# Graph network layers with a Laplacian eigenbasis found by multisection

A Trainium2 kernel in raw Bass, and a series of changes to it. Each change is traced through the code, then its result is given.

The kernel builds a graph Laplacian, reduces it to tridiagonal form with reflectors, searches its eigenvalues, recovers eigenvectors as a basis, and runs four network layers over `X`. Each stage gives each engine that it uses its own instruction queue, and explicit semaphores order the queues. `layer0_stage` takes 16 matrices per iteration in two streams of eight: PE fills three PSUM banks per stream, ACT applies the activation functions, DVE normalises and combines, and `Steps` numbers each list's increments. Beside it, `Multisection` runs 4 rounds of 8 chunks, in which DVE evaluates 16 polynomials per chunk into `poly`, and Pool turns them into `sign` and sums agreements of neighbouring signs into `count`. `chunk_ready`, `counted` and `narrowed` tie DVE's polynomials to Pool's counts.

## The inputs

The reference program's inputs, by name, type and shape:

~~~text
x: float32 [128, 128, 128]
adj: float32 [128, 128]
L0_gnn_Wg0: float32 [128, 128]
L0_gnn_bg0: float32 [128]
L0_gnn_Wg1: float32 [128, 128]
L0_gnn_bg1: float32 [128]
L0_gnn_Wih: float32 [4, 512, 128]
L0_gnn_Whh: float32 [4, 512, 128]
L0_gnn_bih: float32 [4, 512]
L0_gnn_bhh: float32 [4, 512]
L1_gnn_W1: float32 [128, 128]
L1_gnn_b1: float32 [128]
L1_gnn_W2: float32 [128, 128]
L1_gnn_b2: float32 [128]
L2_gnn_W1: float32 [256, 128]
L2_gnn_b1: float32 [256]
L2_gnn_g1: float32 [256]
L2_gnn_be1: float32 [256]
L2_gnn_W2: float32 [128, 256]
L2_gnn_b2: float32 [128]
L2_gnn_g2: float32 [128]
L2_gnn_be2: float32 [128]
L3_gnn_W1: float32 [128, 256]
L3_gnn_W2: float32 [256, 512]
L3_gnn_W3: float32 [512, 128]
~~~

## The kernel

This version passes the check below. Parts that the changes do not touch are left out, as marked.

~~~python
from contextlib import ExitStack
import concourse.bass as bass
from concourse import mybir
P = 128
ALU = mybir.AluOpType
ACT = mybir.ActivationFunctionType
F32 = mybir.dt.float32
AX_X = mybir.AxisListType.X
ds = bass.ds
class Tools:
    def __init__(self, nc, ctx, stage):
        self.nc, self.ctx, self.stage = nc, ctx, stage
    def sb(self, name, shape, dt=F32):
        return self.ctx.enter_context(self.nc.sbuf_tensor(f"{self.stage}_{name}", shape, dt))
    def psum(self, name, shape):
        return self.ctx.enter_context(self.nc.psum_tensor(f"{self.stage}_{name}", shape, F32))
    def sem(self, name):
        return self.ctx.enter_context(self.nc.semaphore(f"{self.stage}_{name}"))
def constants(nc, keep):
    t = Tools(nc, keep, "constant")
    c = {
        "ident": t.sb("ident", [P, P]),
# ... lines 23 to 27 left out
def graph_stage(nc, c, keep, load):
# ... lines 29 to 31 left out
    with ExitStack() as ctx:
# ... lines 33 to 48 left out
        def _(sp):
            sp.dma_start(g["adj"][:], load["adj"]).then_inc(loaded, 16)
            sp.dma_start(g["adjT"][:], load["adjT"]).then_inc(loaded, 16)
            sp.dma_start(b0[:], load["bg0"].rearrange("(p a) -> p a", a=1)).then_inc(loaded, 16)
        @block.gpsimd
        def _(pool):
            nc.gpsimd.memset(c["ident"][:], 0.0).then_inc(ones_set, 1)
            nc.gpsimd.memset(c["neg_half"][:], -0.5).then_inc(ones_set, 1)
            nc.gpsimd.memset(c["ones"][:], 1.0).then_inc(ones_set, 1)
            nc.gpsimd.memset(c["half"][:], 0.5).then_inc(ones_set, 1)
            pool.wait_ge(ones_set, 1)
            nc.gpsimd.affine_select(out=c["ident"][:], in_=c["ident"][:], compare_op=ALU.not_equal, fill=1.0,
                                    base=0, pattern=[[-1, P]], channel_multiplier=1).then_inc(ident_set, 1)
            pool.wait_ge(degrees, 1)
            pool.wait_ge(ones_set, 4)
            nc.gpsimd.tensor_tensor(small[:, 8:10], small[:, 6:8], c["neg_half"][:, 0:2], ALU.pow).then_inc(pooled, 1)
        @block.tensor
        def _(pe):
            pe.wait_ge(diag_ready, 1)
            for n in range(2):
                mm = nc.tensor.matmul(ps[:, 0, n * P:(n + 1) * P], c["ones"][:], diag_scale[:, n, :], start=True, stop=True)
            mm.then_inc(rows_ready, 1)
            mm = nc.tensor.matmul(ps[:, 1, 0:P], c["ones"][:], g["adjT"][:], start=True, stop=True)
            mm.then_inc(rows_ready, 1)
        @block.vector
        def _(dve):
            n_links = [0]
            def link(ins):
                n_links[0] += 1
                ins.then_inc(chain, 1)
                dve.wait_ge(chain, n_links[0])
            dve.wait_ge(loaded, 48)
# ... lines 81 to 88 left out
            link(nc.vector.tensor_scalar(small[:, 6:7], small[:, 4:5], 1e-37, None, ALU.max))
            nc.vector.tensor_scalar(small[:, 7:8], small[:, 4:5], 1.0, None, ALU.add).then_inc(degrees, 1)
            link(nc.vector.tensor_tensor(sums[:], g["adj"][:], g["adjT"][:], ALU.add))
            link(nc.vector.tensor_scalar(sums[:], sums[:], -0.5, None, ALU.mult))
# ... lines 93 to 97 left out
            link(nc.vector.tensor_scalar(diag_scale[:, 0, :], c["ident"][:], small[:, 10:11], None, ALU.mult))
            nc.vector.tensor_scalar(diag_scale[:, 1, :], c["ident"][:], small[:, 9:10], None, ALU.mult).then_inc(diag_ready, 1)
            dve.wait_ge(rows_ready, 1)
            link(nc.vector.scalar_tensor_tensor(g["lap"][:], g["lap"][:], small[:, 10:11], ps[:, 0, 0:P], ALU.mult, ALU.mult))
# ... lines 102 to 105 left out
GRID = 32
ROUNDS = 4
CHUNK = 16
INTERVAL = 4.0
CHUNKS = P // CHUNK
# ... lines 111 to 119 left out
def reduction_stage(nc, c, lap, qT):
    with ExitStack() as ctx:
# ... lines 122 to 151 left out
        STEPS = P - 2
        UNROLL = 3
        @block.gpsimd
        def _(pool):
            nc.gpsimd.memset(below[:], 1.0).then_inc(set_up, 1)
            nc.gpsimd.memset(unit[:, 0:P], 0.0).then_inc(set_up, 1)
            nc.gpsimd.memset(unit[:, P:P + 1], 1.0).then_inc(set_up, 1)
            nc.gpsimd.memset(unit[:, P + 1:], 0.0).then_inc(set_up, 1)
            nc.gpsimd.tensor_copy(spread[:, 2:], c["ident"][:]).then_inc(set_up, 1)
            pool.wait_ge(set_up, 5)
            nc.gpsimd.affine_select(out=below[:], in_=below[:], compare_op=ALU.is_gt, fill=0.0,
                                    base=0, pattern=[[-1, P]], channel_multiplier=1).then_inc(set_up, 1)
            nc.gpsimd.tensor_copy(spread[:, 1:2], c["ident"][:, 1:2]).then_inc(pick_ready, 1)
            with pool.Fori(0, STEPS - 1) as k:
                pool.wait_ge(spread_ready, k + 1)
                nc.gpsimd.tensor_copy(spread[:, 1:2], c["ident"][:, ds(k + 2, 1)]).then_inc(pick_ready, 1)
        @block.tensor
        def _(pe):
            MM = nc.tensor.matmul
            pe.wait_ge(set_up, 6)
            with pe.Fori(0, STEPS) as k:
                pe.wait_ge(column_ready, k + 1)
                pe.wait_ge(pick_ready, k + 1)
                MM(ps_x[:, 0:2 + P], xm.to_broadcast([P, P]), spread[:], start=True, stop=True).then_inc(spread_ready, 1)
                pe.wait_ge(reflector_ready, k + 1)
                MM(av_rows, v.to_broadcast([P, P]), lap[:], start=True, stop=True).then_inc(product_ready, 1)
                MM(av, lap[:], v, start=True, stop=True).then_inc(column_product_ready, 1)
                MM(ps_q, v.to_broadcast([P, P]), qT[:], start=True, stop=True).then_inc(q_product_ready, 1)
        @block.scalar
        def _(act):
            act.wait_ge(tiny_set, 1)
            for k in range(STEPS):
                act.wait_ge(spread_ready, k + 1)
                nc.scalar.activation(SG, al, ACT.Sign, bias=tiny[:, 0:1]).then_inc(sign_ready, 1)
                nc.scalar.activation(NR, n2, ACT.Sqrt).then_inc(norm_ready, 1)
        @block.vector
        def _(dve):
            V = nc.vector
# ... lines 190 to 193 left out
            LINKS = 16
            with dve.Fori(0, STEPS // UNROLL) as k3:
                for m in range(UNROLL):
                    k = k3 * UNROLL + m
                    n = [1]
                    def step(ins):
                        n[0] += 1
                        ins.then_inc(chain, 1)
                    def own(back=0):
                        dve.wait_ge(chain, k3 * (UNROLL * LINKS) + (m * LINKS + n[0] - back))
                    V.tensor_tensor(xm, lap[:, ds(k, 1)], below[:, ds(k, 1)], ALU.mult).then_inc(column_ready, 1)
# ... lines 205 to 241 left out
def bands_stage(nc, c, lap, T):
    with ExitStack() as ctx:
# ... lines 244 to 255 left out
        def _(pool):
            nc.gpsimd.memset(above[:], 0.0).then_inc(set_up, 1)
            pool.wait_ge(set_up, 1)
            nc.gpsimd.affine_select(out=above[:], in_=above[:], compare_op=ALU.not_equal, fill=1.0,
                                    base=1, pattern=[[-1, P]], channel_multiplier=1).then_inc(set_up, 1)
        @block.tensor
        def _(pe):
            pe.wait_ge(bands_ready, 1)
            nc.tensor.matmul(pr[:, 0, :], c["ones"][:], work[:], start=True, stop=True)
            nc.tensor.matmul(pr[:, 1, :], c["ones"][:], work2[:], start=True, stop=True).then_inc(rows_ready, 1)
        @block.vector
        def _(dve):
            n_links = [0]
            def link(ins):
                n_links[0] += 1
                ins.then_inc(chain, 1)
                dve.wait_ge(chain, n_links[0])
            V = nc.vector
# ... lines 274 to 296 left out
class Multisection:
# ... lines 298 to 315 left out
        self.chain = t.sem("chain")
    BEGIN, RESCALE, END = 3, 7, 6
    LINKS = BEGIN + 2 * P + (CHUNKS - 1) * RESCALE - CHUNKS + END
    def first(self, pool):
        G = self.nc.gpsimd
        G.memset(self.zero[:], 0.0).then_inc(self.set_up, 1)
        G.iota(self.index[:], pattern=[[0, 1]], base=-P, channel_multiplier=2,
               allow_small_or_imprecise_dtypes=True).then_inc(self.set_up, 1)
        G.iota(self.grid[:], pattern=[[1, GRID]], base=1, channel_multiplier=0,
               allow_small_or_imprecise_dtypes=True).then_inc(self.set_up, 1)
        G.memset(self.sign[:], 0.0).then_inc(self.counted, 2)
        G.memset(self.count[:], 0.0).then_inc(self.narrowed, 1)
        pool.wait_ge(self.set_up, 3)
    def count_chunk(self, pool, r, q):
        tt = self.nc.gpsimd.tensor_tensor
        number = r * CHUNKS + q
        pool.wait_ge(self.chunk_ready, number + 1)
        pool.wait_ge(self.counted, number + 2)
        tt(self.zero[:], self.zero[:], self.zero[:], ALU.mult)
        self.nc.gpsimd.tensor_scalar(self.sign[:], self.poly[:, q % 2, 1:CHUNK + 2, :], 0.0, 0.5, ALU.is_ge,
                                     ALU.subtract).then_inc(self.signs_ready, 1)
        pool.wait_ge(self.signs_ready, number + 1)
        if q == 0:
            pool.wait_ge(self.narrowed, r + 1)
        to = self.agree if q else self.count
        agree = tt(to[:], self.sign[:, 0:CHUNK, :], self.sign[:, 1:CHUNK + 1, :], ALU.mult)
        if q:
            agree.then_inc(self.agree_ready, 1)
            pool.wait_ge(self.agree_ready, r * (CHUNKS - 1) + q)
            agree = tt(self.count[:], self.count[:], self.agree[:], ALU.add)
        agree.then_inc(self.counted, 1)
    def link(self, dve, r, ins):
        self.n += 1
        ins.then_inc(self.chain, 1)
        dve.wait_ge(self.chain, r * self.LINKS + self.n)
    def begin_round(self, dve, r):
        V = self.nc.vector
        self.n = self.at = 0
        self.link(dve, r, V.tensor_scalar(self.points[:], self.grid[:], self.T.spacing[:], self.T.start[:],
                                          ALU.mult, ALU.add))
        dve.wait_ge(self.counted, r * CHUNKS + 1)
        self.link(dve, r, V.memset(self.poly[:, 0, 0, :], 0.0))
        self.link(dve, r, V.memset(self.poly[:, 0, 1, :], 1.0))
    def advance(self, dve, r, steps):
        stt, term = self.nc.vector.scalar_tensor_tensor, self.term
        for _ in range(steps):
# ... lines 362 to 368 left out
            if self.at % CHUNK:
                self.link(dve, r, ins)
                continue
            ins.then_inc(self.chunk_ready, 1)
            dve.wait_ge(self.chunk_ready, r * CHUNKS + q + 1)
            if q < CHUNKS - 1:
                self.rescale(dve, r, q)
    def rescale(self, dve, r, q):
# ... lines 377 to 383 left out
        self.link(dve, r, V.reciprocal(term[:], term[:]))
        dve.wait_ge(self.counted, r * CHUNKS + q + 2)
        self.link(dve, r, V.tensor_tensor(following[:, 0, :], before, term[:], ALU.mult))
        self.link(dve, r, V.tensor_tensor(following[:, 1, :], last, term[:], ALU.mult))
    def end_round(self, dve, r):
        V, term, number = self.nc.vector, self.term, self.number
        dve.wait_ge(self.counted, (r + 1) * CHUNKS + 2)
        self.link(dve, r, V.tensor_reduce(term[:], self.count[:].rearrange("p i f -> p f i"), AX_X, ALU.add))
        self.link(dve, r, V.tensor_scalar(term[:], term[:], 4.0, self.index[:], ALU.mult, ALU.is_le))
# ... lines 393 to 395 left out
        self.link(dve, r, V.tensor_scalar(self.T.spacing[:], self.T.spacing[:], 1.0 / (GRID + 1), None, ALU.mult))
        V.memset(number[:], 0.0).then_inc(self.narrowed, 1)
        assert self.n == self.LINKS and self.at == P, (self.n, self.LINKS)
def vectors_stage(nc, c, T, basis, basisT):
    with ExitStack() as ctx:
# ... lines 401 to 408 left out
        X = t.sb("shifted_diagonals", [P, P, 2])
        D = t.sb("pivots", [P, P, 2])
        R = t.sb("pivot_reciprocals", [P, P, 2])
        pair = t.sb("pair", [P, 2])
        Zt = t.sb("vectorsT", [P, P])
        Z = t.sb("vectors", [P, P])
# ... lines 415 to 425 left out
        W, LAM, CNT, GM, GK, NN, RN, COR, SGN, TOL, DMAX = (s[:, i:i + 1] for i in range(11))
# ... lines 427 to 429 left out
        def _(pool):
            for n, w in enumerate((1.0, 8.0, 1.0, 64.0, 1.0, 8.0, 1.0)):
                nc.gpsimd.memset(weights[:, n:n + 1], w).then_inc(set_up, 1)
            pool.wait_ge(norm2_ready, 1)
            nc.gpsimd.tensor_tensor(RN, NN, c["neg_half"][:, 0:1], ALU.pow).then_inc(root_ready, 1)
        @block.tensor
        def _(pe):
            pe.wait_ge(zt_ready, 1)
            nc.tensor.transpose(pz, Zt[:], c["ident"][:]).then_inc(z_ready, 1)
            pe.wait_ge(z_copied, 1)
            nc.tensor.matmul(pu[:, 0, :], qT[:], Z[:], start=True, stop=True)
            nc.tensor.matmul(pu[:, 1, :], Z[:], qT[:], start=True, stop=True).then_inc(u_ready, 1)
        @block.vector
        def _(dve):
            n_links = [0]
            def link(ins):
                n_links[0] += 1
                ins.then_inc(chain, 1)
                dve.wait_ge(chain, n_links[0])
            V = nc.vector
# ... lines 450 to 459 left out
            LINKS_PASS = BEFORE2 + (P - 1) * 3 + AFTER2
            with dve.Fori(0, 2) as w:
                n = [0]
                def link_pass(ins):
                    n[0] += 1
                    ins.then_inc(chain, 1)
                    dve.wait_ge(chain, w * LINKS_PASS + base2 + n[0])
                link_pass(V.tensor_scalar(X[:], dd[:], LAM, 1e-30, ALU.subtract, ALU.add))
# ... lines 468 to 496 left out
            n_links[0] = base2 + 2 * LINKS_PASS
            V.tensor_scalar(DMAX, dB[:, 0:1], 1.0, None, ALU.mult).then_inc(norm2_ready, 1)
            dve.wait_ge(root_ready, 1)
            link(V.tensor_scalar(Zt[:], Zt[:], RN, None, ALU.mult))
            CUTS = P // 16 - 1
# ... lines 502 to 519 left out
            link(V.tensor_scalar(SGN, SGN, 1.0, None, ALU.subtract))
            V.tensor_scalar(Zt[:], Zt[:], SGN, None, ALU.mult).then_inc(zt_ready, 1)
            dve.wait_ge(z_ready, 1)
            V.tensor_copy(Z[:], pz).then_inc(z_copied, 1)
# ... lines 524 to 526 left out
class Steps:
    def __init__(self, sem, names):
        self.sem, self.names = sem, list(names)
        self.n, self.emitted = len(self.names), 0
        assert len(set(self.names)) == self.n
    def done(self, ins, name):
        assert self.names[self.emitted % self.n] == name, (self.names[self.emitted % self.n], name)
        self.emitted += 1
        ins.then_inc(self.sem, 1)
    def after(self, i, name):
        return (i + 1) * self.n + self.names.index(name) + 1
    def after_last(self, i, name):
        return i * self.n + self.names.index(name) + 1
GROUP = 8
HALF = GROUP // 2
S = range(2)
BANKS = 3
ITERATIONS = P // (GROUP * len(S))
EPS = 1e-5
def raise_all(nc, credit, steps):
    with nc.Block() as block:
        @block.gpsimd
        def _(pool):
            for n, st in enumerate(steps):
                nc.gpsimd.memset(credit[:, n:n + 1], 0.0).then_inc(st.sem, st.n)
def wait_for_bank(pe, i, tiles, name, readers):
    k = tiles.names.index(name)
    if k >= BANKS:
        steps, step = readers[tiles.names[k - BANKS]]
        pe.wait_ge(steps.sem, steps.after(i, step))
    else:
        last = max(n for n in range(tiles.n) if n % BANKS == k % BANKS)
        steps, step = readers[tiles.names[last]]
        pe.wait_ge(steps.sem, steps.after_last(i, step))
NORM_DVE = ("sum", "mean", "centre", "square_sum", "variance", "normed")
def norm_piece(nc, dve, i, name, s, x, out, squares, stat, combined, activated, rooted, tag=""):
    V, stat, out, combined = nc.vector, stat[s], out[s], combined[s]
    def own(name):
        dve.wait_ge(combined.sem, combined.after(i, name + tag))
    if name == "sum":
        ins = V.tensor_reduce(stat[:, 0, :], x[s], AX_X, ALU.add)
    elif name == "mean":
        own("sum")
        ins = V.tensor_scalar(stat[:, 0, :], stat[:, 0, :], 1.0 / P, None, ALU.mult)
    elif name == "centre":
        own("mean")
        ins = V.tensor_tensor(out[:], x[s], stat[:, 0, :].unsqueeze(2).to_broadcast([P, GROUP, P]), ALU.subtract)
    elif name == "square_sum":
        dve.wait_ge(activated[s].sem, activated[s].after(i, "square" + tag))
        ins = V.tensor_reduce(stat[:, 1, :], squares[s][:], AX_X, ALU.add)
    elif name == "variance":
        own("square_sum")
        ins = V.tensor_scalar(stat[:, 1, :], stat[:, 1, :], 1.0 / P, EPS, ALU.mult, ALU.add)
    else:
        dve.wait_ge(rooted[s].sem, rooted[s].after(i, "root" + tag))
        ins = V.scalar_tensor_tensor(out[:], out[:], 0.0, stat[:, 2, :].unsqueeze(2).to_broadcast([P, GROUP, P]),
                                     ALU.max, ALU.mult)
    combined.done(ins, name + tag)
def norm_vector(nc, dve, i, x, out, squares, stat, combined, activated, rooted, tag=""):
    for name in NORM_DVE:
        for s in S:
            norm_piece(nc, dve, i, name, s, x, out, squares, stat, combined, activated, rooted, tag)
def norm_scalar(nc, act, i, out, squares, combined, activated, tag="", streams=S):
    for s in streams:
        act.wait_ge(combined[s].sem, combined[s].after(i, "centre" + tag))
        activated[s].done(nc.scalar.activation(squares[s][:], out[s][:], ACT.Square), "square" + tag)
def norm_pool(nc, pool, i, c, stat, combined, rooted, tag=""):
    for s in S:
        pool.wait_ge(combined[s].sem, combined[s].after(i, "variance" + tag))
        rooted[s].done(nc.gpsimd.tensor_tensor(stat[s][:, 2, :], stat[s][:, 1, :], c["neg_half"][:], ALU.pow),
                       "root" + tag)
def group_of(X, i, s):
    assert not isinstance(i, int) or i < ITERATIONS
    return X[:, ds(i * (GROUP * len(S)) + s * GROUP, GROUP), :]
def half_of(X, i, s, h):
    return X[:, ds(i * (GROUP * len(S)) + s * GROUP + h * HALF, HALF), :]
def as_graphs(tile):
    return tile.rearrange("p (b n) -> p b n", n=P)
def layer0_stage(nc, c, X, g, T, load):
    with ExitStack() as ctx:
        search = Multisection(nc, ctx, T)
        assert ITERATIONS == 2 * ROUNDS
        t = Tools(nc, ctx, "layer0")
        w_ih = t.sb("w_ih", [P, 4, 4 * P])
        w_hh = t.sb("w_hh", [P, 4, 4 * P])
        bias, bias_hh = t.sb("gate_bias", [P, 16]), t.sb("gate_bias_hh", [P, 16])
        wg0, wg1 = t.sb("wg0", [P, P]), t.sb("wg1", [P, P])
        bg1 = t.sb("bg1_rows", [P, P])
        H = [t.sb(f"normed{s}", [P, GROUP, P]) for s in S]
        G = [t.sb(f"mixed{s}", [P, GROUP, P]) for s in S]
        M = [t.sb(f"hidden{s}", [P, GROUP, P]) for s in S]
        F = [t.sb(f"nodes{s}", [P, GROUP, P]) for s in S]
        gate = [t.sb(f"gates{s}", [P, 4, 512]) for s in S]
        cell = [t.sb(f"cell{s}", [P, 512]) for s in S]
        new = [t.sb(f"cell_input{s}", [P, 512]) for s in S]
        tanh = [t.sb(f"cell_tanh{s}", [P, 512]) for s in S]
        state = [t.sb(f"state{s}", [P, 512]) for s in S]
        stat = [t.sb(f"norm_stats{s}", [P, 3, GROUP]) for s in S]
        bank = [[t.psum(f"bank{s}{n}", [P, 512]) for n in range(BANKS)] for s in S]
        credit = t.sb("credit", [P, 12])
        spare = t.sb("spare", [P, 1])
        lstm = [(1, 0, 0), (1, 0, 1)] + [(p, j, 0) for p in (2, 3, 4) for j in range(p)]
        def gates_of(j):
            return (0, 2, 3) if j == 0 else (0, 2, 1, 3)
        def nodes_of(p, j):
            return slice(j, j + p * (P // p - 1) + 1, p)
        def columns_of(p):
            return (HALF if p == 1 else GROUP) * (P // p)
        tiles = [(k, h) for k in ("agg0", "lin0", "lin1", "agg1") for h in range(2)]
        tiles += [("gate", *step, q) for step in lstm for q in gates_of(step[1])]
        tiles += [("back", h) for h in range(2)]
        acts = [(k, h) for k in ("copy", "relu0", "relu1") for h in range(2)]
        dves = [(k, h) for k in ("bias0", "bias1") for h in range(2)]
        for step in lstm:
            acts += [("gate", *step, q) for q in gates_of(step[1])] + [("tanh", *step)]
            dves += [("input", *step), ("kept", *step)] if step[1] else []
            dves += [("cell", *step), ("state", *step)]
        dves += [("add", h) for h in range(2)]
        tile_ready = [Steps(t.sem(f"tile_ready{s}"), tiles) for s in S]
        activated = [Steps(t.sem(f"activated{s}"), acts) for s in S]
        combined = [Steps(t.sem(f"combined{s}"), dves) for s in S]
        normed = [Steps(t.sem(f"normed{s}"), NORM_DVE) for s in S]
        squared = [Steps(t.sem(f"squared{s}"), ["square"]) for s in S]
        rooted = [Steps(t.sem(f"inverse_deviation{s}"), ["root"]) for s in S]
        loaded = t.sem("layer0_weights_loaded")
        prepared = t.sem("gate_bias_summed")
        reader = []
        for s in S:
            r = {name: (activated[s], name) for name in tiles if name[0] == "gate"}
# ... lines 656 to 658 left out
                r["lin1", h] = combined[s], ("bias1", h)
                r["agg1", h] = activated[s], ("relu1", h)
                r["back", h] = combined[s], ("add", h)
            reader.append(r)
        def tile(s, name):
            return bank[s][tiles.index(name) % BANKS]
        raise_all(nc, credit, [st for group in (tile_ready, activated, combined, normed, squared, rooted) for st in group])
        block = ctx.enter_context(nc.Block())
        @block.sync
        def _(sp):
            for dst, src in ((w_ih[:], load["w_ihT"]), (w_hh[:], load["w_hhT"]), (bias[:], load["b_ih"]),
                             (bias_hh[:], load["b_hh"]), (wg0[:], load["wg0"]), (wg1[:], load["wg1"]),
                             (bg1[:], load["bg1"].partition_broadcast(P))):
                sp.dma_start(dst, src).then_inc(loaded, 16)
        @block.gpsimd
        def _(pool):
            search.first(pool)
            norm_pool(nc, pool, 0, c, stat, normed, rooted)
            with pool.Fori(0, ROUNDS) as r:
                for part in range(2):
                    for q in range(CHUNKS // 2):
                        search.count_chunk(pool, r, part * (CHUNKS // 2) + q)
                        if q == 1:
                            norm_pool(nc, pool, r * 2 + part + 1, c, stat, normed, rooted)
        @block.tensor
        def _(pe):
            MM = nc.tensor.matmul
            pe.wait_ge(loaded, 7 * 16)
            with pe.Fori(0, ITERATIONS) as i:
                for s in S:
                    pe.wait_ge(normed[s].sem, normed[s].after(i, "normed"))
                    for h in range(2):
                        wait_for_bank(pe, i, tile_ready[s], ("agg0", h), reader[s])
                        for b in range(HALF):
                            mm = MM(tile(s, ("agg0", h))[:, b * P:(b + 1) * P], H[s][:, h * HALF + b, :],
                                    g["adjT"][:], start=True, stop=True)
                        tile_ready[s].done(mm, ("agg0", h))
                for s in S:
                    for h in range(2):
                        wait_for_bank(pe, i, tile_ready[s], ("lin0", h), reader[s])
                        pe.wait_ge(activated[s].sem, activated[s].after(i, ("copy", h)))
                        tile_ready[s].done(MM(tile(s, ("lin0", h))[:], wg0[:], G[s][:, h * HALF:(h + 1) * HALF, :],
                                              start=True, stop=True), ("lin0", h))
                for s in S:
                    for h in range(2):
                        wait_for_bank(pe, i, tile_ready[s], ("lin1", h), reader[s])
                        pe.wait_ge(activated[s].sem, activated[s].after(i, ("relu0", h)))
                        for b in range(HALF):
                            mm = MM(tile(s, ("lin1", h))[:, b * P:(b + 1) * P], M[s][:, h * HALF + b, :], wg1[:],
                                    start=True, stop=True)
                        tile_ready[s].done(mm, ("lin1", h))
                for s in S:
                    for h in range(2):
                        wait_for_bank(pe, i, tile_ready[s], ("agg1", h), reader[s])
                        pe.wait_ge(combined[s].sem, combined[s].after(i, ("bias1", h)))
                        for b in range(HALF):
                            mm = MM(tile(s, ("agg1", h))[:, b * P:(b + 1) * P], G[s][:, h * HALF + b, :],
                                    g["adjT"][:], start=True, stop=True)
                        tile_ready[s].done(mm, ("agg1", h))
                for n, step in enumerate(lstm):
                    p, j, h = step
                    for s in S:
                        if p == 1:
                            pe.wait_ge(activated[s].sem, activated[s].after(i, ("relu1", h)))
                            x = F[s][:, h * HALF:(h + 1) * HALF, :]
                        else:
# ... lines 725 to 743 left out
        @block.scalar
        def _(act):
            A = nc.scalar.activation
            def wait_tile(i, s, name):
                act.wait_ge(tile_ready[s].sem, tile_ready[s].after(i, name))
            act.wait_ge(prepared, 1)
            norm_scalar(nc, act, 0, H, G, normed, squared)
            with act.Fori(0, ITERATIONS) as i:
                for s in S:
                    for h in range(2):
                        wait_tile(i, s, ("agg0", h))
                        activated[s].done(A(G[s][:, h * HALF:(h + 1) * HALF, :], as_graphs(tile(s, ("agg0", h))[:]),
                                            ACT.Copy), ("copy", h))
                for s in S:
                    for h in range(2):
                        act.wait_ge(combined[s].sem, combined[s].after(i, ("bias0", h)))
                        half = M[s][:, h * HALF:(h + 1) * HALF, :]
                        activated[s].done(A(half, half, ACT.Relu), ("relu0", h))
# ... lines 762 to 766 left out
                for step in lstm:
                    p, j, h = step
                    n = columns_of(p)
                    for s in S:
# ... lines 771 to 775 left out
                            k = (p - 1) * 4 + q
                            activated[s].done(A(gate[s][:, q, 0:n], tile(s, ("gate", *step, q))[:, 0:n],
                                                ACT.Tanh if q == 2 else ACT.Sigmoid, bias=bias[:, k:k + 1]),
                                              ("gate", *step, q))
                        act.wait_ge(combined[s].sem, combined[s].after(i, ("cell", *step)))
                        activated[s].done(A(tanh[s][:, 0:n], cell[s][:, 0:n], ACT.Tanh), ("tanh", *step))
                        if step == (3, 0, 0):
                            norm_scalar(nc, act, i + 1, H, G, normed, squared, streams=(s,))
        @block.vector
        def _(dve):
            V = nc.vector
            def wait_tile(i, s, name):
                dve.wait_ge(tile_ready[s].sem, tile_ready[s].after(i, name))
            def wait_act(i, s, name):
                dve.wait_ge(activated[s].sem, activated[s].after(i, name))
            dve.wait_ge(loaded, 7 * 16)
            V.tensor_tensor(bias[:], bias[:], bias_hh[:], ALU.add).then_inc(prepared, 1)
            polynomials_beside = {(1, 0, 1): 2, (2, 0, 0): 2, (2, 1, 0): 5, (3, 0, 0): 2, (3, 1, 0): 5, (3, 2, 0): 5,
                                  (4, 0, 0): 2, (4, 1, 0): 5, (4, 2, 0): 4}
            dve.wait_ge(search.set_up, 3)
            norm_beside = {(2, 0, 0): ("sum",), (2, 1, 0): ("mean", "centre"), (3, 1, 0): ("square_sum",),
                           (3, 2, 0): ("variance",), (4, 2, 0): ("normed",)}
            norm_vector(nc, dve, 0, [group_of(X, 0, s) for s in S], H, G, stat, normed, squared, rooted)
            with dve.Fori(0, ROUNDS) as r:
                for part in range(2):
                    i = r * 2 + part
                    ahead = [group_of(X, (i + 1) & (ITERATIONS - 1), s) for s in S]
                    if part == 0:
                        search.begin_round(dve, r)
                    for s in S:
                        for h in range(2):
                            wait_tile(i, s, ("lin0", h))
                            combined[s].done(V.tensor_tensor(
                                M[s][:, h * HALF:(h + 1) * HALF, :], as_graphs(tile(s, ("lin0", h))[:]),
                                g["row_sum_bias"][:].unsqueeze(1).to_broadcast([P, HALF, P]), ALU.add), ("bias0", h))
                    for s in S:
# ... lines 812 to 816 left out
                    for step in lstm:
                        p, j, h = step
                        n = columns_of(p)
                        for s in S:
# ... lines 821 to 839 left out
                                out = state[s][:, 0:n]
                            a, b = gate[s][:, 3, 0:n], tanh[s][:, 0:n]
                            if p == 1 or j == p - 1:
                                a, b = (v.rearrange("p (b w) -> p b w", w=P // p) for v in (a, b))
                            combined[s].done(V.tensor_tensor(out, a, b, ALU.mult), ("state", *step))
                            search.advance(dve, r, polynomials_beside.get(step, 0))
                            for name in norm_beside.get(step, ()):
                                if name == "sum":
                                    V.memset(spare[:], 0.0)
                                if name == "centre":
                                    dve.wait_ge(tile_ready[s].sem, tile_ready[s].after(i, ("agg0", 1)))
                                norm_piece(nc, dve, i + 1, name, s, ahead, H, G, stat, normed, squared, rooted)
                    for s in S:
                        for h in range(2):
                            wait_tile(i, s, ("back", h))
                            x = half_of(X, i, s, h)
                            combined[s].done(V.tensor_tensor(x, x, as_graphs(tile(s, ("back", h))[:]), ALU.add), ("add", h))
                    if part == 1:
                        search.end_round(dve, r)
def stream_sems(t, tiles, acts, dves, roots):
    return ([Steps(t.sem(f"tile_ready{s}"), tiles) for s in S], [Steps(t.sem(f"activated{s}"), acts) for s in S],
            [Steps(t.sem(f"combined{s}"), dves) for s in S], [Steps(t.sem(f"inverse_deviation{s}"), roots) for s in S])
def layer1_stage(nc, c, X, Y, stats, g, basis, basisT, load):
    with ExitStack() as ctx:
# ... lines 864 to 867 left out
        H = [t.sb(f"normed{s}", [P, GROUP, P]) for s in S]
        G = [t.sb(f"mixed{s}", [P, GROUP, P]) for s in S]
        M = [t.sb(f"hidden{s}", [P, GROUP, P]) for s in S]
# ... lines 871 to 894 left out
        def tile(s, name):
            return bank[s][tiles.index(name) % BANKS]
# ... lines 897 to 899 left out
        def _(sp):
            for dst, src in ((w1[:], load["l1_w1"]), (w2[:], load["l1_w2"]),
                             (b1[:], load["l1_b1"].rearrange("(p a) -> p a", a=1)),
                             (b2[:], load["l1_b2"].partition_broadcast(P)), (w1_next[:], load["l2_w1T"])):
                sp.dma_start(dst, src).then_inc(loaded, 16)
        @block.gpsimd
        def _(pool):
            with pool.Fori(0, ITERATIONS) as i:
                norm_pool(nc, pool, i, c, stat, combined, rooted)
                norm_pool(nc, pool, i, c, stat, combined, rooted, "_next")
        @block.tensor
        def _(pe):
            MM = nc.tensor.matmul
            pe.wait_ge(loaded, 5 * 16)
            with pe.Fori(0, ITERATIONS) as i:
# ... lines 915 to 917 left out
                for s in S:
                    pe.wait_ge(combined[s].sem, combined[s].after(i, "normed"))
                    for h in range(2):
                        out = start(s, ("to_basis", h))
# ... lines 922 to 924 left out
                for s in S:
                    for h in range(2):
                        out = start(s, ("lin1", h))
                        pe.wait_ge(activated[s].sem, activated[s].after(i, ("copy", h)))
                        tile_ready[s].done(MM(out[:], w1[:], G[s][:, h * HALF:(h + 1) * HALF, :], start=True, stop=True),
                                           ("lin1", h))
# ... lines 931 to 959 left out
        def _(act):
            A = nc.scalar.activation
            def wait_tile(i, s, name):
                act.wait_ge(tile_ready[s].sem, tile_ready[s].after(i, name))
# ... lines 964 to 983 left out
        def _(dve):
            V = nc.vector
            def wait_tile(i, s, name):
                dve.wait_ge(tile_ready[s].sem, tile_ready[s].after(i, name))
# ... lines 988 to 1013 left out
def layer2_stage(nc, c, Y, stats, stats_out, load):
    with ExitStack() as ctx:
# ... lines 1016 to 1021 left out
        R = [t.sb(f"hidden{s}", [P, 2, GROUP, P]) for s in S]
# ... lines 1023 to 1035 left out
        def tile(s, name):
            return bank[s][tiles.index(name) % BANKS]
# ... lines 1038 to 1040 left out
        def _(sp):
            for dst, src in ((w1[:], load["l2_w1T"]), (w2[:], load["l2_w2T"]), (b1[:], load["l2_b1"]),
                             (g1[:], load["l2_g1"]), (be1[:], load["l2_be1"]),
                             (b2[:], load["l2_b2"].rearrange("(p a) -> p a", a=1))):
                sp.dma_start(dst, src).then_inc(loaded, 16)
        @block.gpsimd
        def _(pool):
            pool.wait_ge(variance_ready, 1)
            nc.gpsimd.tensor_tensor(root[:], root[:], c["neg_half"][:, 0:2], ALU.pow).then_inc(root_ready, 1)
        @block.tensor
        def _(pe):
            MM = nc.tensor.matmul
            pe.wait_ge(loaded, 6 * 16)
            with pe.Fori(0, ITERATIONS) as i:
                for s in S:
                    for h in range(2):
                        for f in range(2):
                            wait_for_bank(pe, i, tile_ready[s], ("lin1", h, f), reader[s])
                            tile_ready[s].done(MM(tile(s, ("lin1", h, f))[:], w1[:, f * P:(f + 1) * P],
                                                  half_of(Y, i, s, h), start=True, stop=True), ("lin1", h, f))
                for s in S:
                    for h in range(2):
                        wait_for_bank(pe, i, tile_ready[s], ("lin2", h), reader[s])
                        for f in range(2):
                            pe.wait_ge(activated[s].sem, activated[s].after(i, ("relu", h, f)))
                            mm = MM(tile(s, ("lin2", h))[:], w2[:, f, :], R[s][:, f, h * HALF:(h + 1) * HALF, :],
                                    start=(f == 0), stop=(f == 1))
                        tile_ready[s].done(mm, ("lin2", h))
        @block.scalar
        def _(act):
            A = nc.scalar.activation
            act.wait_ge(scaled, 1)
            with act.Fori(0, ITERATIONS) as i:
                for s in S:
                    for h in range(2):
                        for f in range(2):
                            act.wait_ge(tile_ready[s].sem, tile_ready[s].after(i, ("lin1", h, f)))
                            activated[s].done(A(R[s][:, f, h * HALF:(h + 1) * HALF, :],
                                                as_graphs(tile(s, ("lin1", h, f))[:]), ACT.Relu,
                                                bias=offset[:, f:f + 1], scale=scale[:, f:f + 1]), ("relu", h, f))
                for s in S:
                    for h in range(2):
                        act.wait_ge(tile_ready[s].sem, tile_ready[s].after(i, ("lin2", h)))
                        activated[s].done(A(half_of(Y, i, s, h), as_graphs(tile(s, ("lin2", h))[:]), ACT.Identity,
                                            bias=b2[:, 0:1]), ("bias", h))
        @block.vector
        def _(dve):
            V = nc.vector
            n_links = [0]
            def link(ins):
                n_links[0] += 1
                ins.then_inc(chain, 1)
                dve.wait_ge(chain, n_links[0])
            dve.wait_ge(loaded, 6 * 16)
            for f in range(2):
                link(V.bn_aggr(mv[:, f, :], stats[:, f, :, :].rearrange("p a b -> p (a b)")))
            V.tensor_scalar(root[:], mv[:, :, 1], EPS, None, ALU.add).then_inc(variance_ready, 1)
            link(V.tensor_tensor(mean[:], mv[:, :, 0], b1[:], ALU.add))
            dve.wait_ge(root_ready, 1)
# ... lines 1100 to 1109 left out
def layer3_stage(nc, c, X, Y, stats_out, g, load, out):
    with ExitStack() as ctx:
# ... lines 1112 to 1116 left out
        H = [t.sb(f"normed{s}", [P, GROUP, P]) for s in S]
        G = [t.sb(f"mixed{s}", [P, GROUP, P]) for s in S]
        N1 = [t.sb(f"hidden1_{s}", [P, HALF, 2 * P]) for s in S]
        T2 = [t.sb(f"mixed2_{s}", [P, 2, HALF, P]) for s in S]
        R = [t.sb(f"hidden2_{s}", [P, 4, HALF, P]) for s in S]
# ... lines 1122 to 1152 left out
        def tile(s, name):
            return bank[s][tiles.index(name) % BANKS]
# ... lines 1155 to 1157 left out
        def _(sp):
            for dst, src in ((w1[:], load["l3_w1"]), (w2[:], load["l3_w2"].rearrange("(k p) n -> p k n", p=P)),
                             (w3[:], load["l3_w3"].rearrange("(k p) n -> p k n", p=P)),
                             (g2[:], load["l2_g2"].rearrange("(p a) -> p a", a=1)),
                             (be2[:], load["l2_be2"].rearrange("(p a) -> p a", a=1))):
                sp.dma_start(dst, src).then_inc(loaded, 16)
            with sp.Fori(0, ITERATIONS) as i:
                for h in range(2):
                    for s in S:
                        sp.wait_ge(combined[s].sem, combined[s].after(i, ("add", h)))
                        sp.dma_start(half_of(out, i, s, h), half_of(X, i, s, h)).then_inc(stored, 16)
            sp.wait_ge(stored, ITERATIONS * 4 * 16)
        @block.gpsimd
        def _(pool):
            pool.wait_ge(variance_ready, 1)
            nc.gpsimd.tensor_tensor(root[:], root[:], c["neg_half"][:, 0:1], ALU.pow).then_inc(root_ready, 1)
            with pool.Fori(0, ITERATIONS) as i:
                norm_pool(nc, pool, i, c, stat, combined, rooted)
        @block.tensor
        def _(pe):
            MM = nc.tensor.matmul
# ... lines 1179 to 1236 left out
        def _(act):
            A = nc.scalar.activation
            def wait_tile(i, s, name):
                act.wait_ge(tile_ready[s].sem, tile_ready[s].after(i, name))
# ... lines 1241 to 1274 left out
        def _(dve):
            V = nc.vector
            n_links = [0]
            def link(ins):
                n_links[0] += 1
                ins.then_inc(chain, 1)
                dve.wait_ge(chain, n_links[0])
            def wait_tile(i, s, name):
                dve.wait_ge(tile_ready[s].sem, tile_ready[s].after(i, name))
# ... lines 1284 to 1309 left out
def program(nc, load, out):
    with ExitStack() as keep:
        t = Tools(nc, keep, "network")
        c = constants(nc, keep)
        X = t.sb("x", [P, P, P])
# ... lines 1315 to 1319 left out
            def _(sp):
                sp.dma_start(X[:], load["x"]).then_inc(x_loaded, 16)
        T = Tridiagonal(nc, keep)
# ... lines 1323 to 1326 left out
            def _(dve):
                dve.wait_ge(x_loaded, 16)
                nc.vector.tensor_copy(c["half"][:], c["half"][:])
        layer0_stage(nc, c, X, g, T, load)
        vectors_stage(nc, c, T, basis, basisT)
        Y = t.sb("y", [P, P, P])
# ... lines 1333 to 1336 left out
def kernel(**inputs):
# ... lines 1338 to 1357 left out
    for name, v in laid_out.items():
        v = np.ascontiguousarray(v)
        arrays[f"in_{name}"] = v
        load[name] = nc.dram_tensor(f"in_{name}", v.shape, mybir.dt.from_np(v.dtype), kind="ExternalInput").ap()
    out = nc.dram_tensor("result", (P, P, P), F32, kind="ExternalOutput").ap()
# ... lines 1363 to 1366 left out
~~~

## The check

Each version is built for the chip and then run in the instruction-level simulator with its race detector on. The run must end, and the outputs must be finite and agree with the reference within bounds. A version can fail by a data race (a PSUM bank conflict among them), a semaphore race, a deadlock, NaN or inf, wrong values, a read of memory that it has not written, or a refusal by the build. The simulator fills memory that was never written with NaN and refuses most reads of bytes that still belong to an earlier tile.

## Change 1, to the kernel above

This one passes the check and is taken as given; a later change starts from it.

~~~diff
--- before.py
+++ after.py
@@ -596,7 +596,6 @@
         rooted[s].done(nc.gpsimd.tensor_tensor(stat[s][:, 2, :], stat[s][:, 1, :], c["neg_half"][:], ALU.pow),
                        "root" + tag)
 def group_of(X, i, s):
-    assert not isinstance(i, int) or i < ITERATIONS
     return X[:, ds(i * (GROUP * len(S)) + s * GROUP, GROUP), :]
 def half_of(X, i, s, h):
     return X[:, ds(i * (GROUP * len(S)) + s * GROUP + h * HALF, HALF), :]
@@ -623,8 +622,7 @@
         state = [t.sb(f"state{s}", [P, 512]) for s in S]
         stat = [t.sb(f"norm_stats{s}", [P, 3, GROUP]) for s in S]
         bank = [[t.psum(f"bank{s}{n}", [P, 512]) for n in range(BANKS)] for s in S]
-        credit = t.sb("credit", [P, 12])
-        spare = t.sb("spare", [P, 1])
+        credit = t.sb("credit", [P, 8])
         lstm = [(1, 0, 0), (1, 0, 1)] + [(p, j, 0) for p in (2, 3, 4) for j in range(p)]
         def gates_of(j):
             return (0, 2, 3) if j == 0 else (0, 2, 1, 3)
@@ -635,8 +633,8 @@
         tiles = [(k, h) for k in ("agg0", "lin0", "lin1", "agg1") for h in range(2)]
         tiles += [("gate", *step, q) for step in lstm for q in gates_of(step[1])]
         tiles += [("back", h) for h in range(2)]
-        acts = [(k, h) for k in ("copy", "relu0", "relu1") for h in range(2)]
-        dves = [(k, h) for k in ("bias0", "bias1") for h in range(2)]
+        acts = ["square"] + [(k, h) for k in ("copy", "relu0", "relu1") for h in range(2)]
+        dves = list(NORM_DVE) + [(k, h) for k in ("bias0", "bias1") for h in range(2)]
         for step in lstm:
             acts += [("gate", *step, q) for q in gates_of(step[1])] + [("tanh", *step)]
             dves += [("input", *step), ("kept", *step)] if step[1] else []
@@ -645,8 +643,6 @@
         tile_ready = [Steps(t.sem(f"tile_ready{s}"), tiles) for s in S]
         activated = [Steps(t.sem(f"activated{s}"), acts) for s in S]
         combined = [Steps(t.sem(f"combined{s}"), dves) for s in S]
-        normed = [Steps(t.sem(f"normed{s}"), NORM_DVE) for s in S]
-        squared = [Steps(t.sem(f"squared{s}"), ["square"]) for s in S]
         rooted = [Steps(t.sem(f"inverse_deviation{s}"), ["root"]) for s in S]
         loaded = t.sem("layer0_weights_loaded")
         prepared = t.sem("gate_bias_summed")
@@ -662,7 +658,7 @@
             reader.append(r)
         def tile(s, name):
             return bank[s][tiles.index(name) % BANKS]
-        raise_all(nc, credit, [st for group in (tile_ready, activated, combined, normed, squared, rooted) for st in group])
+        raise_all(nc, credit, [st for group in (tile_ready, activated, combined, rooted) for st in group])
         block = ctx.enter_context(nc.Block())
         @block.sync
         def _(sp):
@@ -673,20 +669,18 @@
         @block.gpsimd
         def _(pool):
             search.first(pool)
-            norm_pool(nc, pool, 0, c, stat, normed, rooted)
             with pool.Fori(0, ROUNDS) as r:
                 for part in range(2):
+                    norm_pool(nc, pool, r * 2 + part, c, stat, combined, rooted)
                     for q in range(CHUNKS // 2):
                         search.count_chunk(pool, r, part * (CHUNKS // 2) + q)
-                        if q == 1:
-                            norm_pool(nc, pool, r * 2 + part + 1, c, stat, normed, rooted)
         @block.tensor
         def _(pe):
             MM = nc.tensor.matmul
             pe.wait_ge(loaded, 7 * 16)
             with pe.Fori(0, ITERATIONS) as i:
                 for s in S:
-                    pe.wait_ge(normed[s].sem, normed[s].after(i, "normed"))
+                    pe.wait_ge(combined[s].sem, combined[s].after(i, "normed"))
                     for h in range(2):
                         wait_for_bank(pe, i, tile_ready[s], ("agg0", h), reader[s])
                         for b in range(HALF):
@@ -747,8 +741,8 @@
             def wait_tile(i, s, name):
                 act.wait_ge(tile_ready[s].sem, tile_ready[s].after(i, name))
             act.wait_ge(prepared, 1)
-            norm_scalar(nc, act, 0, H, G, normed, squared)
             with act.Fori(0, ITERATIONS) as i:
+                norm_scalar(nc, act, i, H, G, combined, activated)
                 for s in S:
                     for h in range(2):
                         wait_tile(i, s, ("agg0", h))
@@ -779,8 +773,6 @@
                                               ("gate", *step, q))
                         act.wait_ge(combined[s].sem, combined[s].after(i, ("cell", *step)))
                         activated[s].done(A(tanh[s][:, 0:n], cell[s][:, 0:n], ACT.Tanh), ("tanh", *step))
-                        if step == (3, 0, 0):
-                            norm_scalar(nc, act, i + 1, H, G, normed, squared, streams=(s,))
         @block.vector
         def _(dve):
             V = nc.vector
@@ -793,15 +785,12 @@
             polynomials_beside = {(1, 0, 1): 2, (2, 0, 0): 2, (2, 1, 0): 5, (3, 0, 0): 2, (3, 1, 0): 5, (3, 2, 0): 5,
                                   (4, 0, 0): 2, (4, 1, 0): 5, (4, 2, 0): 4}
             dve.wait_ge(search.set_up, 3)
-            norm_beside = {(2, 0, 0): ("sum",), (2, 1, 0): ("mean", "centre"), (3, 1, 0): ("square_sum",),
-                           (3, 2, 0): ("variance",), (4, 2, 0): ("normed",)}
-            norm_vector(nc, dve, 0, [group_of(X, 0, s) for s in S], H, G, stat, normed, squared, rooted)
             with dve.Fori(0, ROUNDS) as r:
                 for part in range(2):
                     i = r * 2 + part
-                    ahead = [group_of(X, (i + 1) & (ITERATIONS - 1), s) for s in S]
                     if part == 0:
                         search.begin_round(dve, r)
+                    norm_vector(nc, dve, i, [group_of(X, i, s) for s in S], H, G, stat, combined, activated, rooted)
                     for s in S:
                         for h in range(2):
                             wait_tile(i, s, ("lin0", h))
@@ -843,12 +832,6 @@
                                 a, b = (v.rearrange("p (b w) -> p b w", w=P // p) for v in (a, b))
                             combined[s].done(V.tensor_tensor(out, a, b, ALU.mult), ("state", *step))
                             search.advance(dve, r, polynomials_beside.get(step, 0))
-                            for name in norm_beside.get(step, ()):
-                                if name == "sum":
-                                    V.memset(spare[:], 0.0)
-                                if name == "centre":
-                                    dve.wait_ge(tile_ready[s].sem, tile_ready[s].after(i, ("agg0", 1)))
-                                norm_piece(nc, dve, i + 1, name, s, ahead, H, G, stat, normed, squared, rooted)
                     for s in S:
                         for h in range(2):
                             wait_tile(i, s, ("back", h))
~~~

## Change 2, on top of change 1

This one passes the check and is taken as given; later changes start from it.

~~~diff
--- before.py
+++ after.py
@@ -342,6 +342,7 @@
         if q:
             agree.then_inc(self.agree_ready, 1)
             pool.wait_ge(self.agree_ready, r * (CHUNKS - 1) + q)
+            pool.wait_ge(self.counted, number + 2)
             agree = tt(self.count[:], self.count[:], self.agree[:], ALU.add)
         agree.then_inc(self.counted, 1)
     def link(self, dve, r, ins):
@@ -559,35 +560,33 @@
         steps, step = readers[tiles.names[last]]
         pe.wait_ge(steps.sem, steps.after_last(i, step))
 NORM_DVE = ("sum", "mean", "centre", "square_sum", "variance", "normed")
-def norm_piece(nc, dve, i, name, s, x, out, squares, stat, combined, activated, rooted, tag=""):
-    V, stat, out, combined = nc.vector, stat[s], out[s], combined[s]
-    def own(name):
-        dve.wait_ge(combined.sem, combined.after(i, name + tag))
-    if name == "sum":
-        ins = V.tensor_reduce(stat[:, 0, :], x[s], AX_X, ALU.add)
-    elif name == "mean":
-        own("sum")
-        ins = V.tensor_scalar(stat[:, 0, :], stat[:, 0, :], 1.0 / P, None, ALU.mult)
-    elif name == "centre":
-        own("mean")
-        ins = V.tensor_tensor(out[:], x[s], stat[:, 0, :].unsqueeze(2).to_broadcast([P, GROUP, P]), ALU.subtract)
-    elif name == "square_sum":
+def norm_vector(nc, dve, i, x, out, squares, stat, combined, activated, rooted, tag=""):
+    V = nc.vector
+    def own(s, name):
+        dve.wait_ge(combined[s].sem, combined[s].after(i, name + tag))
+    for s in S:
+        combined[s].done(V.tensor_reduce(stat[s][:, 0, :], x[s], AX_X, ALU.add), "sum" + tag)
+    for s in S:
+        own(s, "sum")
+        combined[s].done(V.tensor_scalar(stat[s][:, 0, :], stat[s][:, 0, :], 1.0 / P, None, ALU.mult), "mean" + tag)
+    for s in S:
+        own(s, "mean")
+        combined[s].done(V.tensor_tensor(out[s][:], x[s], stat[s][:, 0, :].unsqueeze(2).to_broadcast([P, GROUP, P]),
+                                         ALU.subtract), "centre" + tag)
+    for s in S:
         dve.wait_ge(activated[s].sem, activated[s].after(i, "square" + tag))
-        ins = V.tensor_reduce(stat[:, 1, :], squares[s][:], AX_X, ALU.add)
-    elif name == "variance":
-        own("square_sum")
-        ins = V.tensor_scalar(stat[:, 1, :], stat[:, 1, :], 1.0 / P, EPS, ALU.mult, ALU.add)
-    else:
+        combined[s].done(V.tensor_reduce(stat[s][:, 1, :], squares[s][:], AX_X, ALU.add), "square_sum" + tag)
+    for s in S:
+        own(s, "square_sum")
+        combined[s].done(V.tensor_scalar(stat[s][:, 1, :], stat[s][:, 1, :], 1.0 / P, EPS, ALU.mult, ALU.add),
+                         "variance" + tag)
+    for s in S:
         dve.wait_ge(rooted[s].sem, rooted[s].after(i, "root" + tag))
-        ins = V.scalar_tensor_tensor(out[:], out[:], 0.0, stat[:, 2, :].unsqueeze(2).to_broadcast([P, GROUP, P]),
-                                     ALU.max, ALU.mult)
-    combined.done(ins, name + tag)
-def norm_vector(nc, dve, i, x, out, squares, stat, combined, activated, rooted, tag=""):
-    for name in NORM_DVE:
-        for s in S:
-            norm_piece(nc, dve, i, name, s, x, out, squares, stat, combined, activated, rooted, tag)
-def norm_scalar(nc, act, i, out, squares, combined, activated, tag="", streams=S):
-    for s in streams:
+        combined[s].done(V.scalar_tensor_tensor(out[s][:], out[s][:], 0.0,
+                                                stat[s][:, 2, :].unsqueeze(2).to_broadcast([P, GROUP, P]),
+                                                ALU.max, ALU.mult), "normed" + tag)
+def norm_scalar(nc, act, i, out, squares, combined, activated, tag=""):
+    for s in S:
         act.wait_ge(combined[s].sem, combined[s].after(i, "centre" + tag))
         activated[s].done(nc.scalar.activation(squares[s][:], out[s][:], ACT.Square), "square" + tag)
 def norm_pool(nc, pool, i, c, stat, combined, rooted, tag=""):
~~~

## Change 3, on top of change 2

~~~diff
--- before.py
+++ after.py
@@ -342,7 +342,6 @@
         if q:
             agree.then_inc(self.agree_ready, 1)
             pool.wait_ge(self.agree_ready, r * (CHUNKS - 1) + q)
-            pool.wait_ge(self.counted, number + 2)
             agree = tt(self.count[:], self.count[:], self.agree[:], ALU.add)
         agree.then_inc(self.counted, 1)
     def link(self, dve, r, ins):
~~~

The change removes the wait on `counted` that stands directly before the add into `count` in `count_chunk`. Two things are to be checked: whether the previous chunk's write of `count` is complete, by some remaining wait, before this add reads it, and whether `agree` is complete in memory when the add reads it.

`count` is written by the last Pool instruction of each chunk: the product in chunk 0 of a round, the add in chunks 1 to 7. That instruction carries `agree.then_inc(self.counted, 1)`. `first` has put 2 into `counted`, so after chunk n the value is n + 3. The top of `count_chunk` keeps `pool.wait_ge(self.counted, number + 2)`, which equals n + 3 for n = `number` - 1. For chunk 1 of round 0 it asks for 3, which the memset's 2 and chunk 0's 1 supply. The wait stands before every instruction of the chunk, the add included, so the previous write of `count` is complete when the add reads it.

The product into `agree` carries an increment of `agree_ready`. Chunks 1 to 7 raise it seven times per round, and Pool waits for `r * (CHUNKS - 1) + q`, which is 7r + q and so includes this product. The add is issued behind that wait and reads finished data. The next product into `agree` stands behind the next chunk's wait on `counted`, so the add's read of `agree` is covered as well.

Verdict: it passes the check.

Result: the version passed the check.

## Change 4, on top of change 2

~~~diff
--- before.py
+++ after.py
@@ -330,7 +330,6 @@
         tt = self.nc.gpsimd.tensor_tensor
         number = r * CHUNKS + q
         pool.wait_ge(self.chunk_ready, number + 1)
-        pool.wait_ge(self.counted, number + 2)
         tt(self.zero[:], self.zero[:], self.zero[:], ALU.mult)
         self.nc.gpsimd.tensor_scalar(self.sign[:], self.poly[:, q % 2, 1:CHUNK + 2, :], 0.0, 0.5, ALU.is_ge,
                                      ALU.subtract).then_inc(self.signs_ready, 1)
@@ -342,7 +341,6 @@
         if q:
             agree.then_inc(self.agree_ready, 1)
             pool.wait_ge(self.agree_ready, r * (CHUNKS - 1) + q)
-            pool.wait_ge(self.counted, number + 2)
             agree = tt(self.count[:], self.count[:], self.agree[:], ALU.add)
         agree.then_inc(self.counted, 1)
     def link(self, dve, r, ins):
~~~

The change removes both waits on `counted` in `count_chunk`, leaving those on `chunk_ready`, `signs_ready`, `narrowed` and `agree_ready`. Two things are to be checked: whether `sign` is rewritten only after the earlier accesses to it have finished, and whether the add into `count` is ordered after the previous chunk's write of `count` by a remaining wait.

In chunk 0 of a round the product reads two slices of `sign`, writes `count` and raises only `counted`. `if q:` is false, so no wait follows it in that chunk. Chunk 1 of round 0 waits for `chunk_ready` at 2, multiplies `zero`, and its `tensor_scalar` rewrites `sign`. Before the second increment of `chunk_ready`, `rescale` for q = 0 makes DVE wait for `counted` at 2, which the memset of `sign` in `first` alone supplies. `signs_ready` at 1 was met before the product. Nothing covers the product's read, so the rewrite of `sign` races with it. In chunks 1 to 7 of a round, the wait on `agree_ready` covers that read.

The add into `count` waits for `agree_ready`, raised by an instruction queued behind the previous write of `count`. Each Q7 core is strict FIFO and completion needs all eight cores, so that order holds.

On a chip each core finishes its own 16 partitions of the product before the rewrite (the Trainium skill, "GPSIMD Engine Reference"), so no harm follows there. The race detector requires the wait.

Verdict: it fails with a data race.

Result: the version failed with a data race.

~~~text
RaceCondition: Single-core race (core 0)
WRITE(multisection_signs) without proper synchronization with prior op READ(multisection_signs) which is Pool instruction #163, but this WRITE is only synchronized with Pool instructions through #162.
Prior Instruction I-995 :  PL TensorTensor wait:S[multisection_bracket_narrowed]>=R[Pool_tmp_992] out=[dt.float32@multisection_agreement_counts_set:[[512, 128], [1, 512]]] in=[dt.float32@multisection_signs_set:[[544, 128], [1, 512]], dt.float32@multisection_signs_set+32:[[544, 128], [1, 512]]] op=AluOpType.mult  update:S[multisection_agreements_counted]++1
[cut]
~~~

## Change 5, on top of change 2

~~~diff
--- before.py
+++ after.py
@@ -319,7 +319,7 @@
     def first(self, pool):
         G = self.nc.gpsimd
         G.memset(self.zero[:], 0.0).then_inc(self.set_up, 1)
-        G.iota(self.index[:], pattern=[[0, 1]], base=-P, channel_multiplier=2,
+        G.iota(self.index[:], pattern=[[0, 1]], base=0, channel_multiplier=1,
                allow_small_or_imprecise_dtypes=True).then_inc(self.set_up, 1)
         G.iota(self.grid[:], pattern=[[1, GRID]], base=1, channel_multiplier=0,
                allow_small_or_imprecise_dtypes=True).then_inc(self.set_up, 1)
@@ -342,7 +342,6 @@
         if q:
             agree.then_inc(self.agree_ready, 1)
             pool.wait_ge(self.agree_ready, r * (CHUNKS - 1) + q)
-            pool.wait_ge(self.counted, number + 2)
             agree = tt(self.count[:], self.count[:], self.agree[:], ALU.add)
         agree.then_inc(self.counted, 1)
     def link(self, dve, r, ins):
~~~

The change has `first` fill `index` with an `iota` of base 0 and channel multiplier 1, and removes the wait on `counted` before the add into `count`. Two things are to be checked: whether `index` holds the threshold that `end_round` needs against four times the summed `count`, and whether the previous chunk's write of `count` is ordered before the add.

`sign` holds +0.5 or -0.5, so each product in `count` or `agree` is +0.25 or -0.25. A round sums 8 chunks of 16, 128 products in all. With A agreements among them, `end_round` compares 4 × 0.25 × (A - (128 - A)) = 2A - 128 with `index` by `ALU.is_le`. The search needs one threshold per partition p, A ≤ p, which is 2p - 128. The new `iota` stores p, so the test becomes 2A - 128 ≤ p.

The left side is even, so partitions 0 and 1 both test A ≤ 64, partitions 2 and 3 both test A ≤ 65, and so on up to A ≤ 127. The 128 partitions share 64 thresholds, and no partition tests a limit below 64. Pairs of partitions search for one eigenvalue and half of the spectrum is never sought. `spacing` shrinks by `1.0 / (GRID + 1)` every round regardless.

The write of `count` stays ordered by `pool.wait_ge(self.counted, number + 2)` at the top of the chunk. `vectors_stage` receives this `T` and `basis`, and `layer1_stage` takes a `basis`, so the outputs hold wrong values.

Verdict: it gives wrong values.

Result: the version gave wrong values.

~~~text
output 0 (128, 128, 128): relative error 2.825e-01 (under 2e-2 is asked for); farthest at (0, 11, 70): -2.131114959716797 for -10.858255386352539
~~~
